# A change to a kernel

A Trainium2 kernel in Tile. Each change is traced through the code before it is run; then its result is given, and at the end why.

## The inputs

From the reference program:

~~~python
kernel_name = 'mk_flamingo_gated_d2_seqx_r4_493b93'
~~~

The reference program's inputs, by name, type and shape:

~~~text
x: float32 [4, 512, 512]
ctx_2048: float32 [4, 512, 512]
g_xattn: float32 [2]
g_ffn: float32 [2]
L0_xattn_wq: float32 [512, 512]
L0_xattn_bq: float32 [512]
L0_xattn_wkv: float32 [1024, 512]
L0_xattn_bkv: float32 [1024]
L0_xattn_wp: float32 [512, 512]
L0_xattn_bp: float32 [512]
L0_ffn_gate_w: float32 [512, 8]
L0_ffn_w1: float32 [8, 512, 448]
L0_ffn_w2: float32 [8, 448, 512]
L0_ffn_w3: float32 [8, 512, 448]
L0_ffn_sw1: float32 [512, 448]
L0_ffn_sw2: float32 [448, 512]
L0_ffn_sw3: float32 [512, 448]
L0_ffn_expert_bias: float32 [8]
L1_xattn_ln_w: float32 [512]
L1_xattn_ln_b: float32 [512]
L1_xattn_wq: float32 [2048, 512]
L1_xattn_wq_scale: float32 []
L1_xattn_q_in_scale: float32 [512]
L1_xattn_wqx: float32 [2048, 512]
L1_xattn_wqx_scale: float32 []
L1_xattn_qx_in_scale: float32 [512]
L1_xattn_wk: float32 [1024, 512]
L1_xattn_wk_scale: float32 []
L1_xattn_k_in_scale: float32 [512]
L1_xattn_wv: float32 [1024, 512]
L1_xattn_wv_scale: float32 []
L1_xattn_v_in_scale: float32 [512]
L1_xattn_w_kv_x: float32 [2048, 512]
L1_xattn_qln_w: float32 [128]
L1_xattn_qln_b: float32 [128]
L1_xattn_kln_w: float32 [128]
L1_xattn_kln_b: float32 [128]
L1_xattn_qxln_w: float32 [128]
L1_xattn_qxln_b: float32 [128]
L1_xattn_kxln_w: float32 [128]
L1_xattn_kxln_b: float32 [128]
L1_xattn_wproj: float32 [512, 4096]
L1_xattn_proj_w_scale: float32 []
L1_xattn_proj_in_scale: float32 []
L1_xattn_proj_smooth: float32 [4096]
L1_ffn_w_gate_up: float32 [2816, 512]
L1_ffn_w_down: float32 [512, 1408]
L1_ffn_norm_weight: float32 [512]
~~~

## The kernel

This version passes the check below. Parts that the changes do not touch are left out, as marked.

~~~python
import math
from contextlib import ExitStack
from functools import partial
import concourse.bass as bass
import concourse.tile as tile
from concourse import mybir
from concourse.bass import ts
from concourse.masks import make_identity
from concourse._compat import with_exitstack
F32 = mybir.dt.float32
BF = mybir.dt.bfloat16
F32R = mybir.dt.float32r
U16 = mybir.dt.uint16
I32 = mybir.dt.int32
AF = mybir.ActivationFunctionType
ALU = mybir.AluOpType
AX = mybir.AxisListType
PSUM = bass.MemoryType.PSUM
P = 128
B, S, D = 4, 512, 512
T = B * S
NT = T // P
TB = S // P
KC = D // P
EPS = 1e-5
MAGIC = 12582912.0
BIG = 3.0e38
H0, DH0 = 16, 32
E, HID, HC = 8, 448, 112
NHC = HID // HC
SLOTS = (2 * T + E * (P - 1)) // P
G, HPG, D1 = 8, 2, 128
FP8_MAX = 448.0
NP = G // 2
HP = 2 * HPG
F, FCH = 1408, 352
NF = F // P
_COLS = [
# ... lines 39 to 43 left out
_ROWS = [
# ... lines 45 to 47 left out
def _offsets(parts):
    out, at = {}, 0
    for name, n in parts:
        out[name] = (at, at + n)
        at += n
    return out, at
COLS, NCOLS = _offsets(_COLS)
ROWS, NROWS = _offsets(_ROWS)
class Kernel:
    def __init__(self, ctx, tc, a, out):
# ... lines 58 to 60 left out
        const = ctx.enter_context(tc.tile_pool(name="const", bufs=1))
        self.const = const
        self.small = ctx.enter_context(tc.tile_pool(name="small", bufs=4))
        self.x = const.tile([P, NT, D], F32, name="x_res")
        xv = a["x"].rearrange("(n p) d -> p n d", p=P)
        self.pcol = const.tile([P, NCOLS], F32, name="pcol_sb")
        self.rows = const.tile([P, NROWS], F32, name="rows_sb")
# ... lines 68 to 71 left out
        self.ident = const.tile([P, P], F32, name="ident")
        make_identity(nc, self.ident)
        self.identb = const.tile([P, P], BF, name="identb")
        nc.vector.tensor_copy(self.identb, self.ident)
        self.ones = const.tile([P, P], F32, name="ones")
        nc.gpsimd.memset(self.ones, 1.0)
        self.neghalf = const.tile([P, 8], F32, name="neghalf")
        nc.gpsimd.memset(self.neghalf, -0.5)
        self.tg = const.tile([P, 4], F32, name="tg")
        nc.scalar.activation(self.tg, self.row("gates"), AF.Tanh)
    def col(self, name):
        lo, hi = COLS[name]
        return self.pcol[:, lo:hi]
    def row(self, name):
        lo, hi = ROWS[name]
        return self.rows[:, lo:hi]
    def spread(self, pool, name):
        v = pool.tile([P, D], F32, name=f"{name}_sb")
        self.nc.sync.dma_start(v, self.a[name].partition_broadcast(P))
        return v
    def evac(self, out, in_):
        self.flip ^= 1
        if self.flip:
            self.nc.vector.tensor_copy(out, in_)
        else:
            self.nc.scalar.copy(out, in_)
    def rsqrt_eps(self, out, var, n):
        nc = self.nc
        ve = self.small.tile([P, n], F32, tag="ve")
        nc.vector.tensor_scalar(ve, var, EPS, None, ALU.add)
        nc.gpsimd.tensor_tensor(out, ve, self.neghalf[:, :n], ALU.pow)
    def layernorm(self, pairs):
        nc, n = self.nc, len(pairs)
        mv = self.small.tile([P, n, 2], F32, tag="ln_mv")
        for i, (_, src) in enumerate(pairs):
            st = self.small.tile([P, 6], F32, tag="ln_st")
            nc.vector.bn_stats(st, src)
            nc.vector.bn_aggr(mv[:, i, :], st)
        rstd = self.small.tile([P, n], F32, tag="ln_rstd")
# ... lines 111 to 115 left out
    def int8_scales(self, s, r, amax):
        nc = self.nc
        nc.vector.tensor_scalar(s, amax, 1.0 / 127.0, 1e-8, ALU.mult, ALU.max)
        nc.vector.reciprocal(r, s)
    def absmax(self, out, src):
        self.nc.vector.tensor_reduce(out, src, AX.X, ALU.max, apply_absolute_value=True)
    def round_codes(self, out, src, r, tmp):
        nc = self.nc
        nc.vector.tensor_scalar(tmp, src, r, MAGIC, ALU.mult, ALU.add)
        nc.vector.tensor_scalar(out, tmp, -MAGIC, None, ALU.add)
    def round_e4m3(self, out, y, e, c, t):
        nc = self.nc
        nc.vector.tensor_scalar(e, y.bitcast(U16), 0x7F80, None, ALU.bitwise_and)
        nc.vector.tensor_scalar(c, e.bitcast(BF), 2.0**-6, 1.5 * 2.0**20, ALU.max, ALU.mult)
        nc.gpsimd.tensor_tensor(t, y, c, ALU.add)
        nc.gpsimd.tensor_tensor(out, t, c, ALU.subtract)
    def normalised(self, hn, ps, heads, sq, ws=None, ws2=None):
        nc = self.nc
        nc.scalar.activation(sq, ps, AF.Square)
        ss = self.small.tile([P, heads], F32, tag="g_ss")
        nc.vector.tensor_reduce(ss, sq, AX.X, ALU.add)
        nc.vector.tensor_scalar(ss, ss, ws2 or 1.0 / D1, EPS, ALU.mult, ALU.add)
        rstd = self.small.tile([P, heads], F32, tag="g_rstd")
        nc.gpsimd.tensor_tensor(rstd, ss, self.neghalf[:, :heads], ALU.pow)
        if ws is not None:
            nc.vector.tensor_scalar(rstd, rstd, ws, None, ALU.mult)
        nc.vector.tensor_tensor(
            hn, ps, rstd[:, :, None].to_broadcast([P, heads, D1]), ALU.mult
        )
    def row_of(self, ps, vec):
        nc = self.nc
        diag = self.small.tile([P, P], F32, tag="diag")
        nc.gpsimd.tensor_scalar(diag, self.ident, vec, 1.0, ALU.mult, ALU.mult)
        nc.tensor.matmul(ps, lhsT=self.ones, rhs=diag, start=True, stop=True)
class Codes:
    def __init__(self, k, pool):
        nc = k.nc
        self.k, self.pool = k, pool
        lo, hi = COLS["q_in"][0], COLS["smooth"][1]
        self.rin = pool.tile([P, hi - lo], F32, name="r_in")
        nc.vector.reciprocal(self.rin, k.pcol[:, lo:hi])
    def place(self, i, dtype, name):
        return self.pool.tile([P, KC, S], dtype, tag=f"g_xq{i}", name=name)
    def tokens(self, b, new_xn, new_tmp, new_ps, pool):
        k, nc = self.k, self.k.nc
        xq = [self.place(i, F32R, f"g_xq{i}_{b}") for i in range(4)]
        got = {}
        def norm():
            xn = new_xn(b)
            k.layernorm([(xn[:, t, :], k.x[:, b * TB + t, :]) for t in range(TB)])
            k.layernorm([(xn[:, t, :], xn[:, t, :]) for t in range(TB)])
            got["xn"] = xn
        def codes(c):
            xn = got["xn"]
            pt = new_ps()
            for t in range(TB):
                nc.tensor.transpose(pt[:, ts(t, P)], xn[:, t, ts(c, P)], k.ident)
            lnT = new_tmp()
            nc.vector.tensor_scalar(
                lnT, pt, k.col("ln_w")[:, c : c + 1], k.col("ln_b")[:, c : c + 1],
                ALU.mult, ALU.add,
            )
            for i in range(4):
                j = i * KC + c
                fp8_codes(k, pool, new_tmp(), xq[i][:, c, :], lnT, self.rin[:, j : j + 1])
        return xq, [norm] + [partial(codes, c) for c in range(KC)]
class Line:
    def __init__(self):
        self.now, self.due, self.steps, self.every = 0, {}, [], 1
    def later(self, ticks, step):
        self.due.setdefault(self.now + ticks, []).append(step)
    def fill(self, steps, every):
        self.steps, self.every = list(steps), every
    def tick(self):
        for step in self.due.pop(self.now, []):
            step()
        if self.steps and self.now % self.every == 0:
            self.steps.pop(0)()
        self.now += 1
    def fill_all(self):
        while self.steps:
            self.steps.pop(0)()
    def drain(self):
        while self.due:
            self.tick()
def staggered(pairs):
    steps, last = [], None
    for first, second in pairs:
        steps.append(first)
        if last:
            steps.append(last)
        last = second
    return steps + [last]
def xattn_int8(k):
    nc, tc, a = k.nc, k.tc, k.a
    HG = KC
    with ExitStack() as ctx:
        wpool = ctx.enter_context(tc.tile_pool(name="a_w", bufs=1))
        p1 = ctx.enter_context(tc.tile_pool(name="a_1", bufs=1))
        p2 = ctx.enter_context(tc.tile_pool(name="a_2", bufs=2))
        p4 = ctx.enter_context(tc.tile_pool(name="a_4", bufs=4))
        p5 = ctx.enter_context(tc.tile_pool(name="a_5", bufs=5))
        p6 = ctx.enter_context(tc.tile_pool(name="a_6", bufs=6))
        dram = ctx.enter_context(
            tc.tile_pool(name="a_d", bufs=2, space=bass.MemoryType.DRAM)
        )
        ps_m = ctx.enter_context(tc.tile_pool(name="a_psm", bufs=2, space=PSUM))
        ps_s = ctx.enter_context(tc.tile_pool(name="a_pss", bufs=2, space=PSUM))
        ps_t = ctx.enter_context(tc.tile_pool(name="a_pst", bufs=2, space=PSUM))
        ps_o = ctx.enter_context(tc.tile_pool(name="a_pso", bufs=2, space=PSUM))
# ... lines 226 to 228 left out
        wkvT = wpool.tile([P, KC, 2 * D], F32, name="wkvT")
        nc.sync.dma_start(wkvT, a["wkvT"].rearrange("(c p) o -> p c o", p=P))
        ctxTs = {}
        def load_ctx(b):
            ctxTs[b] = p1.tile([P, KC, S], F32, tag="a_ctxT", name=f"a_ctxT{b}")
            nc.sync.dma_start(
                ctxTs[b], a["ctxT"][:, ts(b, S)].rearrange("(c p) t -> p c t", p=P)
            )
        load_ctx(0)
        zero = wpool.tile([P, D], F32, name="zero")
        nc.gpsimd.memset(zero, 0.0)
        k.slots = tc.dram_tile([SLOTS * P, D], F32, name="slots_in")
# ... lines 241 to 244 left out
        def coded_weight(name):
            am = k.small.tile([P, KC], F32, tag="w_am")
            ws = []
            for oc in range(KC):
                w = p6.tile([P, D], F32, tag="a_tmp", name=f"raw_{name}{oc}")
# ... lines 250 to 252 left out
            s = wpool.tile([P, KC], F32, name=f"s_{name}")
            r = k.small.tile([P, KC], F32, tag="w_r")
            k.int8_scales(s, r, am)
            codes = p1.tile([P, KC, D], BF, tag="a_xc", name=f"codes_{name}")
            for oc, w in enumerate(ws):
                k.round_codes(codes[:, oc, :], w, r[:, oc : oc + 1], w)
            wT = wpool.tile([P, KC, D], BF, name=f"T_{name}")
            for ic in range(KC):
                pt = ps_m.tile([P, D], BF, tag="ps_m", name=f"ptw_{name}{ic}")
# ... lines 262 to 267 left out
        bq = wpool.tile([P, KC], F32, name="bq_scaled")
        nc.vector.tensor_scalar(bq, k.col("bq"), scale, None, ALU.mult)
        wpT, sp = coded_weight("wp")
        pb = ps_m.tile([P, D], F32, tag="ps_m", name="sp_rows")
        for oc in range(KC):
            k.row_of(pb[:, ts(oc, P)], sp[:, oc : oc + 1])
        sp_row = wpool.tile([P, D], F32, name="sp_row")
        k.evac(sp_row, pb)
        def stacked(name, src, bias, order):
            hl = p2.tile([P, 2, S], F32R, tag="a_hl", name=f"hl_{name}")
# ... lines 278 to 281 left out
            by_half = dram.tile([P, 2, S], F32, tag="a_dhl", name=f"dhl_{name}")
            nc.sync.dma_start(by_half, hl.bitcast(F32))
            made = p2.tile([P, 4, S], F32R, tag=f"a_{name[0]}4", name=f"st_{name}")
# ... lines 285 to 290 left out
        def prepare(b):
            ctxT = ctxTs.pop(b)
            v = p2.tile([P, TB, D], F32, tag="a_v", name=f"a_v{b}")
            xc = p1.tile([P, TB, D], BF, tag="a_xc", name=f"a_xc{b}")
            xcT = p1.tile([P, KC, S], BF, tag="a_xcT", name=f"a_xcT{b}")
            sx = k.small.tile([P, TB], F32, tag="x_s", name=f"a_sx{b}")
            sx_row = p1.tile([P, S], F32, tag="a_sxrow", name=f"a_sxrow{b}")
            def codes():
                xns = [
                    p6.tile([P, D], F32, tag="a_tmp", name=f"a_xn{b}_{t}") for t in range(TB)
                ]
                k.layernorm([(xn, k.x[:, b * TB + t, :]) for t, xn in enumerate(xns)])
                am = k.small.tile([P, TB], F32, tag="x_am")
                for t, xn in enumerate(xns):
                    k.absmax(am[:, t : t + 1], xn)
                rx = k.small.tile([P, TB], F32, tag="x_r")
                k.int8_scales(sx, rx, am)
                for t, xn in enumerate(xns):
                    k.round_codes(xc[:, t, :], xn, rx[:, t : t + 1], xn)
            def value(t):
                pv = ps_m.tile([P, D], F32, tag="ps_m")
                for ic in range(KC):
                    nc.tensor.matmul(
                        pv, lhsT=ctxT[:, ic, ts(t, P)], rhs=wkvT[:, ic, D : 2 * D],
                        start=(ic == 0), stop=(ic == KC - 1),
                    )
                nc.vector.tensor_tensor(v[:, t, :], pv, bv, ALU.add)
            def turn(ic):
                pt = ps_m.tile([P, S], BF, tag="ps_m")
                for t in range(TB):
                    nc.tensor.transpose(pt[:, ts(t, P)], xc[:, t, ts(ic, P)], k.identb)
                k.evac(xcT[:, ic, :], pt)
            def scales():
                pb = ps_m.tile([P, S], F32, tag="ps_m")
                for t in range(TB):
                    k.row_of(pb[:, ts(t, P)], sx[:, t : t + 1])
                k.evac(sx_row, pb)
# ... lines 328 to 331 left out
        def heads(b, oc, of):
            ctxT, _, xcT, sx_row = of
            got = {}
            def key():
                pk = ps_m.tile([P, S], F32, tag="ps_m")
                for ic in range(KC):
                    nc.tensor.matmul(
                        pk, lhsT=wkvT[:, ic, ts(oc, P)], rhs=ctxT[:, ic, :],
                        start=(ic == 0), stop=(ic == KC - 1),
                    )
                got["k"] = stacked(
                    f"k{b}_{oc}", pk, k.col("bk")[:, oc : oc + 1], (0, 1, 0, 1)
                )
            def query():
                pq = ps_m.tile([P, S], F32, tag="ps_m")
                for ic in range(KC):
                    nc.tensor.matmul(
                        pq, lhsT=wqT[:, ic, ts(oc, P)], rhs=xcT[:, ic, :],
                        start=(ic == 0), stop=(ic == KC - 1),
                    )
                qs = p6.tile([P, S], F32, tag="a_tmp")
                nc.vector.scalar_tensor_tensor(
                    qs, pq, sq[:, oc : oc + 1], sx_row, ALU.mult, ALU.mult
                )
                got["q"] = stacked(f"q{b}_{oc}", qs, bq[:, oc : oc + 1], (0, 0, 1, 1))
            return got, [key, query]
        def attend(line, b, oc, qk, of, batch):
            v = of[1]
            if oc == 0:
                batch["sums"] = p2.tile([P, TB, H0], F32, tag="a_sums", name=f"a_sums{b}")
            sums = batch["sums"]
            oT = p5.tile([P, S], F32, tag="a_oT", name=f"a_oT{b}_{oc}")
            batch["oT", oc] = oT
            got = {}
            def scores(h, qt):
                pss = ps_s.tile([P, S], F32, tag="ps_s")
# ... lines 368 to 371 left out
                nm = k.small.tile([P, 1], F32, tag="nm")
                nc.vector.tensor_reduce(nm, pss, AX.X, ALU.max, negate=True)
                p = p4.tile([P, S], F32, tag="a_p")
# ... lines 375 to 379 left out
            def turn(h, qt):
                half = qt // 2
                if qt % 2 == 0:
                    got["pT", h, half] = p6.tile(
                        [P, TB, 2 * P], F32, tag="a_pT", name=f"a_pT{b}_{oc}_{h}_{half}"
                    )
                p = got.pop(("p", h, qt))
                pt = ps_t.tile([P, TB, P], F32, tag="ps_t")
                for c in range(TB):
                    nc.tensor.transpose(pt[:, c, :], p[:, ts(c, P)], k.ident)
                k.evac(got["pT", h, half][:, :, ts(qt % 2, P)], pt)
            def weigh(half):
                pTs = [got.pop(("pT", h, half)) for h in range(4)]
                po = ps_o.tile([P, 2 * P], F32, tag="ps_o")
                for c in range(TB):
                    for h in range(4):
                        nc.tensor.matmul(
                            po[ts(h, DH0)], lhsT=v[:, c, ts(oc * 4 + h, DH0)],
                            rhs=pTs[h][:, c, :], start=(c == 0), stop=(c == TB - 1),
                        )
                k.evac(oT[:, ts(half, 2 * P)], po)
            def codes(qt):
                pt = ps_m.tile([P, D], F32, tag="ps_m")
                for c in range(KC):
                    nc.tensor.transpose(pt[:, ts(c, P)], batch["oT", c][:, ts(qt, P)], k.ident)
                rs = k.small.tile([P, H0], F32, tag="a_rs")
                nc.vector.reciprocal(rs, sums[:, qt, :])
                o = p6.tile([P, D], F32, tag="a_tmp")
# ... lines 408 to 413 left out
                am = k.small.tile([P, 1], F32, tag="o_am")
                k.absmax(am, o)
                so = k.small.tile([P, 1], F32, tag="o_s")
                ro = k.small.tile([P, 1], F32, tag="o_r")
                k.int8_scales(so, ro, am)
                c8 = p2.tile([P, D], BF, tag="a_oc")
                k.round_codes(c8, o, ro, o)
                got["c8", qt] = c8, so
            def project(qt):
                c8, so = got.pop(("c8", qt))
                pt = ps_m.tile([P, D], BF, tag="ps_m")
                for c in range(KC):
                    nc.tensor.transpose(pt[:, ts(c, P)], c8[:, ts(c, P)], k.identb)
                c8T = p2.tile([P, D], BF, tag="a_ocT")
                k.evac(c8T, pt)
                pp = ps_m.tile([P, D], F32, tag="ps_m")
# ... lines 430 to 434 left out
                y = p6.tile([P, D], F32, tag="a_tmp")
# ... lines 436 to 450 left out
        line = Line()
        of, steps = prepare(0)
        qk, more = heads(0, 0, of)
        for step in steps + more:
            step()
        for b in range(B):
            batch = {}
            for oc in range(HG):
                now, now_of = qk, of
                if oc + 1 < HG:
                    qk, steps = heads(b, oc + 1, of)
                elif b + 1 < B:
                    load_ctx(b + 1)
                    of, steps = prepare(b + 1)
                    qk, more = heads(b + 1, 0, of)
                    steps = steps + more
                else:
                    steps = []
                line.fill(steps, 1)
# ... lines 470 to 472 left out
def moe(k, split, codes8, scratch):
    nc, tc, a = k.nc, k.tc, k.a
    with ExitStack() as ctx:
        p1 = ctx.enter_context(tc.tile_pool(name="m_1", bufs=1))
        p2 = ctx.enter_context(tc.tile_pool(name="m_2", bufs=2))
        p4 = ctx.enter_context(tc.tile_pool(name="m_4", bufs=5))
        p6 = ctx.enter_context(tc.tile_pool(name="m_6", bufs=6))
        ps = ctx.enter_context(tc.tile_pool(name="m_s", bufs=2))
        ps_m = ctx.enter_context(tc.tile_pool(name="m_psm", bufs=2, space=PSUM))
        ps_h = ctx.enter_context(tc.tile_pool(name="m_psh", bufs=4, space=PSUM))
        ps_o = ctx.enter_context(tc.tile_pool(name="m_pso", bufs=2, space=PSUM))
        rows_in = k.slots
        rows_out = tc.dram_tile([SLOTS * P, D], F32, name="slots_out")
        w13 = [p1.tile([P, KC, 2, HID], F32, name=f"m_w13_{j}") for j in range(2)]
        w2 = [p1.tile([HC, NHC, D], F32, name=f"m_w2_{j}") for j in range(2)]
        def load_shared():
            nc.sync.dma_start(w13[1], a["sw13"])
            nc.sync.dma_start(w2[1], a["sw2"])
        gw = p1.tile([P, KC, E], F32, name="gate_w")
        nc.sync.dma_start(gw, a["gate_w"].rearrange("(c p) e -> p c e", p=P))
        load_shared()
        def iota(shape, name, pattern):
            v = p1.tile(shape, F32, name=name)
            nc.gpsimd.iota(
                v, pattern=pattern, base=0, channel_multiplier=0,
                allow_small_or_imprecise_dtypes=True,
            )
            return v
        iota8 = iota([P, E], "iota8", [[1, E]])
        iota_s = iota([1, SLOTS], "iota_s", [[1, SLOTS]])
        before = p1.tile([P, P], F32, name="before")
# ... lines 504 to 507 left out
        csum = [p1.tile([P, 8 + NT, E], F32, name=f"csum{j}") for j in range(2)]
        esum = [p1.tile([P, 4 + E], F32, name=f"esum{j}") for j in range(2)]
# ... lines 510 to 513 left out
        lg = p1.tile([P, NT, E], F32, name="logits")
        for b in range(B):
            xn.append(p6.tile([P, TB, D], F32, tag="m_big", name=f"m_xn{b}"))
            xT.append(codes8.place(b, F32, f"m_xT{b}"))
        for b in range(B):
            k.layernorm([(xn[b][:, t, :], k.x[:, b * TB + t, :]) for t in range(TB)])
            for c in range(KC):
                pt = ps_m.tile([P, S], F32, tag="ps_m")
                for t in range(TB):
                    nc.tensor.transpose(pt[:, ts(t, P)], xn[b][:, t, ts(c, P)], k.ident)
                k.evac(xT[b][:, c, :], pt)
            pg = ps_m.tile([P, TB, E], F32, tag="ps_m")
# ... lines 526 to 532 left out
        def shared(b):
            h = p6.tile([HC, NHC, S], F32, tag="m_big", name=f"m_h{b}")
            for m in range(NHC):
                pu = ps_h.tile([HC, S], F32, tag="ps_h")
                pw = ps_h.tile([HC, S], F32, tag="ps_h")
                for half, pp in enumerate((pu, pw)):
                    for c in range(KC):
                        nc.tensor.matmul(
                            pp, lhsT=w13[1][:, c, half, ts(m, HC)], rhs=xT[b][:, c, :],
                            start=(c == 0), stop=(c == KC - 1),
                        )
                sl = p4.tile([P, S], F32, tag="m_row", name=f"m_sl{b}_{m}")
                nc.scalar.activation(sl[:HC], pu, AF.Silu)
                nc.vector.tensor_tensor(h[:, m, :], sl[:HC], pw, ALU.mult)
            for t in range(TB):
                po = ps_o.tile([P, D], F32, tag="ps_o")
                for m in range(NHC):
                    nc.tensor.matmul(
                        po, lhsT=h[:, m, ts(t, P)], rhs=w2[1][:, m, :],
                        start=(m == 0), stop=(m == NHC - 1),
                    )
                xt = k.x[:, b * TB + t, :]
                nc.vector.scalar_tensor_tensor(xt, po, k.tg[:, 2:3], xt, ALU.mult, ALU.add)
        def bc(col):
            return col[:, :, None].to_broadcast([P, NT, E])
        def by_expert(name):
            return p1.tile([P, NT, E], F32, name=name)
        def by_token(name):
            return p1.tile([P, NT], F32, name=name)
# ... lines 562 to 591 left out
        pt = ps_m.tile([P, 2, NT, E], F32, tag="ps_m", name="r_counts")
# ... lines 593 to 604 left out
        nt = p1.tile([P, E], F32, name="r_nt")
# ... lines 606 to 620 left out
        ends = p1.tile([1, SLOTS, E], F32, name="r_ends")
# ... lines 622 to 625 left out
        owner = p1.tile([1, SLOTS], F32, name="r_owner")
        nc.vector.tensor_reduce(owner, ends, AX.X, ALU.add)
        owners = p1.tile([1, SLOTS], I32, name="r_owners")
        nc.vector.tensor_scalar(owners, owner, E - 1.0, None, ALU.min)
        where, score = [], []
        for r, hot in enumerate(hots):
# ... lines 632 to 635 left out
            posi = p1.tile([P, NT], I32, name=f"r_posi{r}")
# ... lines 637 to 641 left out
            score.append(s)
        def at_rows(of, r, n):
            return bass.IndirectOffsetOnAxis(ap=where[r][:, n : n + 1], axis=0)
        scatters = []
        for n in range(NT):
            for r in range(2):
                row = p4.tile([P, D], F32, tag="m_row", name=f"m_row{n}_{r}")
                nc.vector.tensor_scalar(
                    row, xn[n // TB][:, n % TB, :], score[r][:, n : n + 1], None, ALU.mult
                )
                scatters.append(
                    nc.gpsimd.indirect_dma_start(rows_in, at_rows(where, r, n), row, None).ins
                )
                tc.declare_no_dep(scatters[-1], group="scatter", reason="rows are distinct")
                tc.add_to_no_dep_group("scatter", scatters[-1])
        for b in range(B):
            shared(b)
        got = {}
        def load(s):
            e = got["e", s] = nc.values_load(
                owners[:, s : s + 1], engines=(mybir.EngineType.SP,), min_val=0, max_val=E - 1,
                skip_runtime_bounds_check_because="it is at most E - 1 by construction",
            )
            got["new", s] = None if s < 2 else e != got["e", s - 2]
            nc.sync.dma_start(w13[s % 2], a["w13"][e], cond=got["new", s])
        def load_rows(s):
            work = p6.tile([P, 4, D], F32, tag="m_big", name=f"m_work{s}")
            rows = nc.scalar.dma_start(work[:, 0, :], rows_in[ts(s, P), :])
            for scatter in scatters:
                tc.add_manual_dep(
                    rows.ins, scatter.name,
                    mybir.DependencyInfo(mybir.DependencyClass.Sync, mybir.DependencyReason.DATA),
                    reason="any of them may write a row of the slot",
                )
            got["work", s] = work
        def load_down(s):
            nc.sync.dma_start(w2[s % 2], a["w2"][got["e", s]], cond=got["new", s])
        def turn_in(s):
            work = got["work", s]
            pt = ps_m.tile([P, KC, P], F32, tag="ps_m")
            for c in range(KC):
                nc.tensor.transpose(pt[:, c, :], work[:, 0, ts(c, P)], k.ident)
            k.evac(work[:, 1, :].rearrange("p (c t) -> p c t", c=KC), pt)
        def up(s):
            work, w = got["work", s], w13[s % 2]
            pu = ps_h.tile([P, HID], F32, tag="ps_h")
            pw = ps_h.tile([P, HID], F32, tag="ps_h")
            for c in range(KC):
                for half, pp in enumerate((pu, pw)):
                    nc.tensor.matmul(
                        pp, lhsT=work[:, 1, ts(c, P)], rhs=w[:, c, half, :],
                        start=(c == 0), stop=(c == KC - 1),
                    )
            nc.scalar.activation(work[:, 2, 0:HID], pu, AF.Silu)
            nc.vector.tensor_tensor(work[:, 2, 0:HID], work[:, 2, 0:HID], pw, ALU.mult)
        def turn_hidden(s):
            work = got["work", s]
            pt = ps_m.tile([P, NHC, P], F32, tag="ps_m")
            for m in range(NHC):
                nc.tensor.transpose(pt[:HC, m, :], work[:, 2, ts(m, HC)], k.ident)
            k.evac(work[:HC, 3, :].rearrange("p (c t) -> p c t", c=NHC), pt[:HC])
        def down(s):
            work, w = got.pop(("work", s)), w2[s % 2]
            po = ps_o.tile([P, D], F32, tag="ps_o")
            for m in range(NHC):
                nc.tensor.matmul(
                    po, lhsT=work[:HC, 3, ts(m, P)], rhs=w[:, m, :],
                    start=(m == 0), stop=(m == NHC - 1),
                )
            y = p4.tile([P, D], F32, tag="m_row", name=f"m_y{s}")
            nc.scalar.activation(y, po, AF.Copy, scale=k.tg[:, 2:3])
            nc.scalar.dma_start(rows_out[ts(s, P), :], y)
# ... lines 714 to 721 left out
        for s in range(SLOTS):
# ... lines 723 to 733 left out
            for _ in range(-(-len(split) // (SLOTS - s))):
                split.pop(0)(ps)
        ctxT = []
        for b in range(B):
            ctxT.append(p6.tile([P, KC, S], F32, tag="m_big", name=f"m_ctxT{b}"))
            nc.sync.dma_start(
                ctxT[b], a["ctxT"][:, ts(b, S)].rearrange("(c p) t -> p c t", p=P)
            )
        kaff = p1.tile([P, 2], F32, name="kx_affine")
        for j, name in enumerate(("kxln_w", "kxln_b")):
            nc.vector.tensor_scalar(
                kaff[:, j : j + 1], k.col(name), 1.0 / math.sqrt(D1), None, ALU.mult
            )
        def fetch(n):
            for r in range(2):
                y = p4.tile([P, D], F32, tag="m_row", name=f"m_got{n}_{r}")
                nc.gpsimd.indirect_dma_start(y, None, rows_out, at_rows(where, r, n))
                xt = k.x[:, n, :]
                nc.vector.tensor_tensor(xt, xt, y, ALU.add)
        def context(i):
            w = p6.tile([P, KC, 512], F32, tag="m_big", name=f"m_wx{i}")
            nc.sync.dma_start(w, a["w_kvx"][i])
            for c in range(KC):
                centred(k, w[:, c, 0:256], 2)
            for b in range(B):
                for t in range(TB):
                    pk = ps_h.tile([P, 2 * 2, D1], F32, tag="ps_h")
                    for c in range(KC):
                        nc.tensor.matmul(
                            pk, lhsT=ctxT[b][:, c, ts(t, P)], rhs=w[:, c, :],
                            start=(c == 0), stop=(c == KC - 1),
                        )
                    hn = p4.tile([P, 2, 2, D1], F32, tag="m_row", name=f"m_hn{i}_{b}_{t}")
                    k.normalised(hn[:, 0], pk[:, 0:2, :], 2, hn[:, 1])
                    kv = p4.tile([P, 2, 2, D1], F32, tag="m_row", name=f"m_kv{i}_{b}_{t}")
                    nc.scalar.copy(kv[:, 1], pk[:, 2:4, :])
                    pt = ps_m.tile([P, 2, P], F32, tag="ps_m")
                    for h in range(2):
                        nc.tensor.transpose(pt[:, h, :], hn[:, 0, h, :], k.ident)
                    nc.vector.tensor_scalar(
                        kv[:, 0], pt, kaff[:, 0:1], kaff[:, 1:2], ALU.mult, ALU.add
                    )
                    nc.sync.dma_start(scratch["kx"][b, i, t], kv)
                yield
        def new_xn(b):
            return p6.tile([P, TB, D], F32, tag="m_big", name=f"g_xn{b}")
        def new_tmp():
            return p4.tile([P, S], F32, tag="m_row", name="m_tmp")
        def new_ps():
            return ps_m.tile([P, S], F32, tag="ps_m", name="m_ps")
        for n in range(TB):
            fetch(n)
        first, steps = codes8.tokens(0, new_xn, new_tmp, new_ps, p2)
        rest = list(range(TB, NT))
        n = 0
        for i in range(NP):
            for _ in context(i):
                n += 1
                if n >= 3 and steps:
                    steps.pop(0)()
                elif rest:
                    for _ in range(2):
                        if rest:
                            fetch(rest.pop(0))
        return first
def centred(k, w, heads):
    nc = k.nc
    wv = w.rearrange("p (h d) -> p h d", d=D1)
    m = k.small.tile([P, heads], F32, tag="s_mean")
    nc.vector.tensor_reduce(m, wv, AX.X, ALU.add)
    nc.vector.tensor_scalar(m, m, -1.0 / D1, None, ALU.mult)
    nc.vector.tensor_tensor(wv, wv, m[:, :, None].to_broadcast([P, heads, D1]), ALU.add)
def split_weights(k):
    nc, tc, a = k.nc, k.tc, k.a
    s = {
        "q": tc.dram_tile([NP, P, KC, 2, 512], F32, name="s_q"),
        "qx": tc.dram_tile([NP, P, KC, 2, 512], F32, name="s_qx"),
        "kv": tc.dram_tile([NP, P, KC, 2, 512], F32, name="s_kv"),
        "kx": tc.dram_tile([B, NP, TB, P, 2, 2, D1], F32, name="s_kx"),
        "proj": tc.dram_tile([NP, 2, HP, P, 2, 512], F32, name="s_proj"),
    }
    def scaled(out, raw, name, c):
        nc.vector.tensor_scalar(out, raw, k.col(name)[:, c : c + 1], None, ALU.mult)
    def halves(pool, raw, to):
        hl = pool.tile([P, 2, 512], F32R, tag="s_hl")
        nc.scalar.copy(hl[:, 0, :], raw)
        nc.gpsimd.tensor_tensor(hl[:, 1, :], raw, hl[:, 0, :].bitcast(F32), ALU.subtract)
        nc.sync.dma_start(to, hl.bitcast(F32))
    def fetch(pool, of):
        raw = pool.tile([P, 512], F32, tag="s_raw")
        nc.sync.dma_start(raw, of)
        return raw
    def query(name, i, c, pool):
        raw = fetch(pool, a[f"w_{name}"][i, :, c, :])
        scaled(raw, raw, f"{name}_in", c)
        centred(k, raw, HP)
        halves(pool, raw, s[name][i, :, c])
    def key_value(i, c, pool):
        raw = fetch(pool, a["w_kv"][i, :, c, :])
        scaled(raw[:, 0:256], raw[:, 0:256], "k_in", c)
        scaled(raw[:, 256:512], raw[:, 256:512], "v_in", c)
        centred(k, raw[:, 0:256], 2)
        halves(pool, raw, s["kv"][i, :, c])
    def project(i, src, h, pool):
        halves(pool, fetch(pool, a["w_proj"][i, src, h]), s["proj"][i, src, h])
    steps = []
# ... lines 840 to 845 left out
def xattn_fp8(k, scratch, codes8, sources):
    nc, tc, a = k.nc, k.tc, k.a
    with ExitStack() as ctx:
        p1 = ctx.enter_context(tc.tile_pool(name="g_1", bufs=1))
        p2 = ctx.enter_context(tc.tile_pool(name="g_2", bufs=2))
        p3 = ctx.enter_context(tc.tile_pool(name="g_3", bufs=3))
        p4 = ctx.enter_context(tc.tile_pool(name="g_4", bufs=4))
        p5 = ctx.enter_context(tc.tile_pool(name="g_5", bufs=5))
        p6 = ctx.enter_context(tc.tile_pool(name="g_6", bufs=6))
        ps_p = ctx.enter_context(tc.tile_pool(name="g_psp", bufs=2, space=PSUM))
        ps_s = ctx.enter_context(tc.tile_pool(name="g_pss", bufs=2, space=PSUM))
        ps_t = ctx.enter_context(tc.tile_pool(name="g_pst", bufs=2, space=PSUM))
        ps_o = ctx.enter_context(tc.tile_pool(name="g_pso", bufs=2, space=PSUM))
        scale = 1.0 / math.sqrt(D1)
        rin = codes8.rin
        ws, ws2 = {}, {}
        for name in ("wq_s", "wqx_s", "wk_s"):
            ws[name] = k.row(name)
            ws2[name] = p1.tile([P, 1], F32, name=f"{name}2")
            nc.vector.tensor_tensor(ws2[name], ws[name], ws[name], ALU.mult)
            nc.vector.tensor_scalar(ws2[name], ws2[name], 1.0 / D1, None, ALU.mult)
        gain = p1.tile([P, 1], F32, name="out_gain")
        nc.vector.tensor_tensor(gain, k.row("pin_s"), k.row("pw_s"), ALU.mult)
        nc.vector.tensor_tensor(gain, gain, k.tg[:, 1:2], ALU.mult)
        kaff = p1.tile([P, 2], F32, name="k_affine")
        for i, name in enumerate(("kln_w", "kln_b")):
            nc.vector.tensor_scalar(kaff[:, i : i + 1], k.col(name), scale, None, ALU.mult)
        def new_xn(b):
            return p3.tile([P, TB, D], F32, tag="g_pT", name=f"g_xn{b}")
        def new_tmp():
            return p5.tile([P, S], F32, tag="g_tmp", name="g_tmp")
        def new_ps():
            return ps_p.tile([P, S], F32, tag="ps_p", name="g_ps")
        def tokens(b):
            return codes8.tokens(b, new_xn, new_tmp, new_ps, p2)
        def load_w(source, i, tag):
            made = []
            for c in range(KC):
                w = p6.tile([P, 2, 512], F32R, tag="g_w", name=f"g_w{source}{tag}_{c}")
                nc.sync.dma_start(w.bitcast(F32), scratch[source][i, :, c])
                made.append(w)
            return made
        def normalised(ps, heads, w_scale, hn):
            sq = p5.tile([P, heads, D1], F32, tag="g_tmp")
            k.normalised(hn, ps, heads, sq, ws[w_scale], ws2[w_scale])
        def project_in(b, i, src, sources):
            tag = f"{b}_{i}_{src}"
            qT = p2.tile([P, HP, S], F32, tag="g_qT", name=f"g_qT{tag}")
            kT = p2.tile([P, 2, S], F32, tag="g_kT", name=f"g_kT{tag}")
            v = p2.tile([P, TB, 2 * D1], F32, tag="g_v", name=f"g_v{tag}")
            got = {}
            def multiply_q(t):
                if t == 0:
                    got["q"] = load_w("qx" if src else "q", i, tag)
                pq = ps_p.tile([P, HP, D1], F32, tag="ps_p")
# ... lines 901 to 907 left out
                hn = p5.tile([P, HP, D1], F32, tag="g_tmp")
                normalised(pq, HP, "wqx_s" if src else "wq_s", hn)
                got["hq", t] = hn
            def turn_q(t):
                hn = got.pop(("hq", t))
                pt = ps_t.tile([P, HP, P], F32, tag="ps_t")
                for h in range(HP):
                    nc.tensor.transpose(pt[:, h, :], hn[:, h, :], k.ident)
                n = "qxln" if src else "qln"
                nc.scalar.activation(
                    qT[:, :, ts(t, P)], pt, AF.Identity,
                    scale=k.col(f"{n}_w"), bias=k.col(f"{n}_b"),
                )
            def multiply_kv(t):
                pk = ps_p.tile([P, 2 * 2, D1], F32, tag="ps_p")
# ... lines 923 to 933 left out
                hn = p5.tile([P, 2, D1], F32, tag="g_tmp")
# ... lines 935 to 938 left out
            def turn_k(t):
                hn = got.pop(("hk", t))
                pt = ps_t.tile([P, 2, P], F32, tag="ps_t")
                for h in range(2):
                    nc.tensor.transpose(pt[:, h, :], hn[:, h, :], k.ident)
                nc.vector.tensor_scalar(
                    kT[:, :, ts(t, P)], pt, kaff[:, 0:1], kaff[:, 1:2], ALU.mult, ALU.add
                )
# ... lines 947 to 960 left out
        def attend(line, b, i, src, qkv):
# ... lines 962 to 964 left out
            for h in range(HP):
                w = p4.tile([P, 2, 512], F32R, tag="g_wp", name=f"g_wp{b}_{i}_{src}_{h}")
                nc.sync.dma_start(w.bitcast(F32), scratch["proj"][i, src, h])
                wp.append(w)
            def scores(n, h, qt):
                pss = ps_s.tile([P, S], F32, tag="ps_s")
# ... lines 971 to 973 left out
                nm = k.small.tile([P, 1], F32, tag="nm")
                nc.vector.tensor_reduce(nm, pss, AX.X, ALU.max, negate=True)
                p = p3.tile([P, S], F32, tag="g_p")
                sm = k.small.tile([P, 1], F32, tag="g_sm")
                nc.scalar.activation(p, pss, AF.Exp, bias=nm, accum_out=sm)
                rs = k.small.tile([P, 1], F32, tag="g_rs")
# ... lines 980 to 982 left out
            def turn(n, h, qt):
                if qt == 0:
                    got["pT"] = p3.tile([P, TB, S], F32, tag="g_pT", name=f"g_pT{b}_{i}_{src}_{h}")
                p = got.pop(n)
                pt = ps_t.tile([P, TB, P], F32, tag="ps_t")
                for c in range(TB):
                    nc.tensor.transpose(pt[:, c, :], p[:, ts(c, P)], k.ident)
                k.evac(got["pT"][:, :, ts(qt, P)], pt)
                if qt == TB - 1:
                    got["full", h] = got.pop("pT")
            def weigh(h):
                pT = got.pop(("full", h))
                po = ps_o.tile([P, S], F32, tag="ps_o")
                for c in range(TB):
                    nc.tensor.matmul(
                        po, lhsT=v[:, c, ts(h // HPG, D1)], rhs=pT[:, c, :],
                        start=(c == 0), stop=(c == TB - 1),
                    )
                cq = p5.tile([P, S], F32R, tag="g_cq", name=f"g_cq{b}_{i}_{src}{h}")
                j = 4 * KC + src * G * HPG + i * HP + h
                fp8_codes(k, p2, new_tmp(), cq, po, rin[:, j : j + 1])
                codes.append(cq)
            def project_out(t):
                po = ps_o.tile([P, D], F32, tag="ps_o")
                for h, cq in enumerate(codes):
                    for half in range(2):
                        nc.tensor.matmul(
                            po, lhsT=cq[:, ts(t, P)], rhs=wp[h][:, half, :],
                            start=(h == 0 and half == 0), stop=(h == HP - 1 and half == 1),
                        )
                xt = k.x[:, b * TB + t, :]
                nc.vector.scalar_tensor_tensor(xt, po, gain, xt, ALU.mult, ALU.add)
# ... lines 1015 to 1024 left out
        line = Line()
        qkv, steps = project_in(0, 0, 0, sources)
        for step in steps:
# ... lines 1028 to 1041 left out
def fp8_codes(k, pool, t, out, src, r):
    nc = k.nc
    y = pool.tile([P, S], BF, tag="f_y")
    nc.vector.tensor_scalar(y, src, r, FP8_MAX, ALU.mult, ALU.min)
    nc.vector.tensor_scalar(y, y, -FP8_MAX, None, ALU.max)
    e = pool.tile([P, S], U16, tag="f_e")
    c = pool.tile([P, S], BF, tag="f_c")
    k.round_e4m3(out, y, e, c, t)
def ffn_ternary(k):
    nc, tc, a = k.nc, k.tc, k.a
    out = k.out.rearrange("(n p) d -> p n d", p=P)
    with ExitStack() as ctx:
        p1 = ctx.enter_context(tc.tile_pool(name="f_1", bufs=1))
        p2 = ctx.enter_context(tc.tile_pool(name="f_2", bufs=2))
        ps_t = ctx.enter_context(tc.tile_pool(name="f_pst", bufs=2, space=PSUM))
        ps_g = ctx.enter_context(tc.tile_pool(name="f_psg", bufs=4, space=PSUM))
        ps_o = ctx.enter_context(tc.tile_pool(name="f_pso", bufs=2, space=PSUM))
        norm_w = k.spread(p1, "norm_w")
        def ternary(name, n, cols):
            codes = p1.tile([P, n, cols], BF, name=f"codes_{name}")
            inv = p1.tile([P, 1], F32, name=f"inv_{name}")
            part = p1.tile([P, n], F32, name=f"part_{name}")
            raws = []
            for i in range(n):
                w = p1.tile([P, cols], F32, tag=f"raw_{name}{i}", name=f"raw_{name}{i}")
# ... lines 1067 to 1071 left out
            tot = p1.tile([P, 1], F32, name=f"tot_{name}")
            nc.vector.tensor_reduce(tot, part, AX.X, ALU.add)
            pm = ps_o.tile([P, 1], F32, tag="ps_o")
            nc.tensor.matmul(pm, lhsT=k.ones, rhs=tot, start=True, stop=True)
            mean = p1.tile([P, 1], F32, name=f"mean_{name}")
# ... lines 1077 to 1079 left out
            sc = p1.tile([P, 1], F32, name=f"sc_{name}")
# ... lines 1081 to 1089 left out
        inv_dg = p1.tile([P, 1], F32, name="inv_dg")
        nc.vector.tensor_tensor(inv_dg, inv_d, k.tg[:, 3:4], ALU.mult)
        def token_codes(codes, src, tmp, gain, tag):
            am = k.small.tile([P, 1], F32, tag=f"{tag}_am")
            k.absmax(am, src)
            r = k.small.tile([P, 1], F32, tag=f"{tag}_r")
            nc.vector.tensor_scalar(am, am, 1e-5, None, ALU.max)
            nc.vector.reciprocal(r, am)
            nc.vector.tensor_scalar(r, r, 127.0, None, ALU.mult)
            dq = k.small.tile([P, 1], F32, tag=f"{tag}_dq")
            nc.vector.reciprocal(dq, r)
            nc.vector.tensor_tensor(dq, dq, gain, ALU.mult)
            k.round_codes(codes, src, r, tmp)
            return dq
        def enter(n):
            xt = k.x[:, n, :]
            xn = p2.tile([P, D], F32, tag="t_xn")
            k.layernorm([(xn, xt)])
            sqr = p2.tile([P, D], F32, tag="t_sq")
            ms = k.small.tile([P, 1], F32, tag="t_ms")
            nc.scalar.activation(sqr, xn, AF.Square, accum_out=ms)
            nc.vector.tensor_scalar(ms, ms, 1.0 / D, None, ALU.mult)
            rr = k.small.tile([P, 1], F32, tag="t_rr")
            k.rsqrt_eps(rr, ms, 1)
            nc.vector.scalar_tensor_tensor(xn, xn, rr, norm_w, ALU.mult, ALU.mult)
            xc = p2.tile([P, D], BF, tag="t_xc")
            dq = token_codes(xc, xn, sqr, inv_g, "tx")
            pt = ps_t.tile([P, D], BF, tag="ps_t")
            for c in range(KC):
                nc.tensor.transpose(pt[:, ts(c, P)], xc[:, ts(c, P)], k.identb)
            xcT = p2.tile([P, D], BF, tag="t_xcT")
            k.evac(xcT, pt)
            return xcT, dq
        def widen(xcT, dq):
            hid = p2.tile([P, F], F32, tag="t_hid")
            for j in range(F // FCH):
                pg = ps_g.tile([P, FCH], F32, tag="ps_g")
                pu = ps_g.tile([P, FCH], F32, tag="ps_g")
# ... lines 1128 to 1133 left out
                gt = p2.tile([P, FCH], F32, tag="t_gt")
                nc.scalar.activation(gt, pg, AF.Relu, scale=dq)
                ut = p2.tile([P, FCH], F32, tag="t_ut")
                nc.vector.scalar_tensor_tensor(ut, pu, dq, gt, ALU.mult, ALU.mult)
                nc.gpsimd.tensor_tensor(hid[:, ts(j, FCH)], ut, gt, ALU.mult)
            tmp = p2.tile([P, F], F32, tag="t_tmp")
            hc = p2.tile([P, F], BF, tag="t_hc")
            dq2 = token_codes(hc, hid, tmp, inv_dg, "th")
            return hc, dq2
        def leave(n, hc, dq2):
            xt = k.x[:, n, :]
            hcT = p2.tile([P, NF, P], BF, tag="t_hcT")
            for f0, f1 in ((0, 8), (8, NF)):
                pt = ps_t.tile([P, f1 - f0, P], BF, tag="ps_t")
# ... lines 1148 to 1150 left out
            po = ps_o.tile([P, D], F32, tag="ps_o")
# ... lines 1152 to 1156 left out
            y = p2.tile([P, D], F32, tag="t_y")
# ... lines 1158 to 1169 left out
def kernel_body(ctx: ExitStack, tc: tile.TileContext, a: dict, out: bass.AP):
    k = Kernel(ctx, tc, a, out)
    xattn_int8(k)
    scratch, split = split_weights(k)
    with tc.tile_pool(name="codes", bufs=1) as pool:
        codes8 = Codes(k, pool)
        first = moe(k, split, codes8, scratch)
        xattn_fp8(k, scratch, codes8, first)
    ffn_ternary(k)
# ... lines 1179 to 1182 left out
    def cols(v, n):
        return v.reshape(n, P).T
# ... lines 1185 to 1202 left out
    rows = np.concatenate([row[name].reshape(-1) for name, _ in _ROWS])
    def lin(w):
        return w.reshape(NP, -1, KC, P).transpose(0, 3, 2, 1)
    def up(w1, w3):
        w = np.stack([w1, w3], axis=-2)
        return np.moveaxis(w.reshape(*w.shape[:-3], KC, P, 2, HID), -4, -3)
    def down(w):
        return np.moveaxis(w.reshape(*w.shape[:-2], NHC, HC, D), -3, -2)
# ... lines 1211 to 1232 left out
def kernel(**inputs):
# ... lines 1234 to 1238 left out
    for name, v in arrays.items():
        t = nc.dram_tensor(name, v.shape, mybir.dt.from_np(v.dtype), kind="ExternalInput")
        a[name[3:-5]] = t.ap()
    out = nc.dram_tensor("out_0_dram", (T, D), F32, kind="ExternalOutput").ap()
# ... lines 1243 to 1247 left out
~~~

## The check

Each version is built for the chip and then run in the instruction-level simulator with its race detector on. The run must end, and the outputs must be finite and agree with the reference within bounds. A version can fail by a data race, a semaphore race, a deadlock, NaN or inf, wrong values, a read of memory that it has not written, or a refusal by the build. The simulator fills memory that was never written with NaN and refuses most reads of bytes that still belong to an earlier tile. Tile gives a tile its slot at its first write; tiles of one tag take their slots in the order in which the code first writes them, while other ready work may be reordered; a deadlock over slots is found when the kernel is built. The race detector takes semaphore waits and drains, with what follows from them, as order. Queue order serves between TensorE's matmuls and transposes, except in the row-tile case below; on another engine it does not order a compute instruction's write after an earlier compute instruction's read, whatever the distance. It also counts as data races, when nothing orders them, two engines on one PSUM bank and 32-partition quadrant, reads included; two matmuls from different row tiles of one tiling mode into one bank and quadrant; and two Pool instructions in which different Q7 cores both read or both write the same 16 partitions, the cores being counted from each operand's start partition. A wait on an engine's compute instruction covers its earlier compute instructions. Most reads of SBUF or PSUM bytes last written under another tensor's name are refused, padding included.

## Change 1, to the kernel above

~~~diff
--- before.py
+++ after.py
@@ -475,7 +475,7 @@
     with ExitStack() as ctx:
         p1 = ctx.enter_context(tc.tile_pool(name="m_1", bufs=1))
         p2 = ctx.enter_context(tc.tile_pool(name="m_2", bufs=2))
-        p4 = ctx.enter_context(tc.tile_pool(name="m_4", bufs=5))
+        p4 = ctx.enter_context(tc.tile_pool(name="m_4", bufs=7))
         p6 = ctx.enter_context(tc.tile_pool(name="m_6", bufs=6))
         ps = ctx.enter_context(tc.tile_pool(name="m_s", bufs=2))
         ps_m = ctx.enter_context(tc.tile_pool(name="m_psm", bufs=2, space=PSUM))
@@ -530,6 +530,7 @@
                         start=(c == 0), stop=(c == KC - 1),
                     )
             k.evac(lg[:, ts(b, TB), :], pg)
+        silus = []
         def shared(b):
             h = p6.tile([HC, NHC, S], F32, tag="m_big", name=f"m_h{b}")
             for m in range(NHC):
@@ -542,7 +543,7 @@
                             start=(c == 0), stop=(c == KC - 1),
                         )
                 sl = p4.tile([P, S], F32, tag="m_row", name=f"m_sl{b}_{m}")
-                nc.scalar.activation(sl[:HC], pu, AF.Silu)
+                silus.append(nc.scalar.activation(sl[:HC], pu, AF.Silu).ins)
                 nc.vector.tensor_tensor(h[:, m, :], sl[:HC], pw, ALU.mult)
             for t in range(TB):
                 po = ps_o.tile([P, D], F32, tag="ps_o")
@@ -673,6 +674,13 @@
                     mybir.DependencyInfo(mybir.DependencyClass.Sync, mybir.DependencyReason.DATA),
                     reason="any of them may write a row of the slot",
                 )
+            tc.add_manual_dep(
+                rows.ins, silus[B * NHC - NHC - 1].name,
+                mybir.DependencyInfo(
+                    mybir.DependencyClass.NoSync, mybir.DependencyReason.SCHED_ONLY
+                ),
+                reason="order of ScalarE's queue",
+            )
             got["work", s] = work
         def load_down(s):
             nc.sync.dma_start(w2[s % 2], a["w2"][got["e", s]], cond=got["new", s])
@@ -750,31 +758,36 @@
                 nc.gpsimd.indirect_dma_start(y, None, rows_out, at_rows(where, r, n))
                 xt = k.x[:, n, :]
                 nc.vector.tensor_tensor(xt, xt, y, ALU.add)
-        def context(i):
+        def context_weights(i):
             w = p6.tile([P, KC, 512], F32, tag="m_big", name=f"m_wx{i}")
             nc.sync.dma_start(w, a["w_kvx"][i])
             for c in range(KC):
                 centred(k, w[:, c, 0:256], 2)
-            for b in range(B):
-                for t in range(TB):
-                    pk = ps_h.tile([P, 2 * 2, D1], F32, tag="ps_h")
-                    for c in range(KC):
-                        nc.tensor.matmul(
-                            pk, lhsT=ctxT[b][:, c, ts(t, P)], rhs=w[:, c, :],
-                            start=(c == 0), stop=(c == KC - 1),
-                        )
-                    hn = p4.tile([P, 2, 2, D1], F32, tag="m_row", name=f"m_hn{i}_{b}_{t}")
-                    k.normalised(hn[:, 0], pk[:, 0:2, :], 2, hn[:, 1])
-                    kv = p4.tile([P, 2, 2, D1], F32, tag="m_row", name=f"m_kv{i}_{b}_{t}")
-                    nc.scalar.copy(kv[:, 1], pk[:, 2:4, :])
-                    pt = ps_m.tile([P, 2, P], F32, tag="ps_m")
-                    for h in range(2):
-                        nc.tensor.transpose(pt[:, h, :], hn[:, 0, h, :], k.ident)
-                    nc.vector.tensor_scalar(
-                        kv[:, 0], pt, kaff[:, 0:1], kaff[:, 1:2], ALU.mult, ALU.add
+            return w
+        def context(i, b, t, w):
+            got = []
+            def multiply():
+                pk = ps_h.tile([P, 2 * 2, D1], F32, tag="ps_h")
+                for c in range(KC):
+                    nc.tensor.matmul(
+                        pk, lhsT=ctxT[b][:, c, ts(t, P)], rhs=w[:, c, :],
+                        start=(c == 0), stop=(c == KC - 1),
                     )
-                    nc.sync.dma_start(scratch["kx"][b, i, t], kv)
-                yield
+                hn = p4.tile([P, 2, 2, D1], F32, tag="m_row", name=f"m_hn{i}_{b}_{t}")
+                k.normalised(hn[:, 0], pk[:, 0:2, :], 2, hn[:, 1])
+                kv = p4.tile([P, 2, 2, D1], F32, tag="m_row", name=f"m_kv{i}_{b}_{t}")
+                nc.scalar.copy(kv[:, 1], pk[:, 2:4, :])
+                got.extend((hn, kv))
+            def turn():
+                hn, kv = got
+                pt = ps_m.tile([P, 2, P], F32, tag="ps_m")
+                for h in range(2):
+                    nc.tensor.transpose(pt[:, h, :], hn[:, 0, h, :], k.ident)
+                nc.vector.tensor_scalar(
+                    kv[:, 0], pt, kaff[:, 0:1], kaff[:, 1:2], ALU.mult, ALU.add
+                )
+                nc.sync.dma_start(scratch["kx"][b, i, t], kv)
+            return multiply, turn
         def new_xn(b):
             return p6.tile([P, TB, D], F32, tag="m_big", name=f"g_xn{b}")
         def new_tmp():
@@ -785,16 +798,22 @@
             fetch(n)
         first, steps = codes8.tokens(0, new_xn, new_tmp, new_ps, p2)
         rest = list(range(TB, NT))
-        n = 0
+        w = context_weights(0)
+        pairs = []
         for i in range(NP):
-            for _ in context(i):
-                n += 1
-                if n >= 3 and steps:
+            for b in range(B):
+                pairs += [context(i, b, t, w) for t in range(TB)]
+            if i + 1 < NP:
+                w = context_weights(i + 1)
+        for n, step in enumerate(staggered(pairs)):
+            step()
+            if n % 8 == 7:
+                if n >= 3 * 8 and steps:
                     steps.pop(0)()
-                elif rest:
-                    for _ in range(2):
-                        if rest:
-                            fetch(rest.pop(0))
+                for _ in range(2 if n < 3 * 8 else 1):
+                    if rest:
+                        fetch(rest.pop(0))
+        assert not steps and not rest
         return first
 def centred(k, w, heads):
     nc = k.nc
~~~

### Trace

**Step 1. The hunks in order.**
- `m_4` goes from `bufs=5` to `bufs=7`: tag `m_row`, [P, 512] F32, 2 KiB a slot, 4 KiB more per partition.
- `silus = []` is added, and each Silu's instruction is recorded in it.
- `load_rows` gains a `NoSync` edge from the row DMA to `silus[B * NHC - NHC - 1]`.
- `context(i)` splits into `context_weights(i)` (tag `m_big`, 6 slots of 8 KiB, filled by DMA and centred) and `context(i, b, t, w)`, which returns `multiply` (tags `ps_h`, `m_row`) and `turn` (tags `ps_m`, `m_row`).
- The driver builds `pairs` for all `i`, then runs `staggered(pairs)`, with `fetch` and the token steps in between.

**Step 2. Pool size.** The growth is 2 x 2048 = 4096 bytes. `_COLS`, `_ROWS` and the pieces of the router are left out, so no full total can be formed. The large visible parts are:
- `x_res` 32 KiB
- `m_big` 48 KiB
- `w13` 2 x 14 KiB = 28 KiB
- `w2` 16 KiB
- `m_row` 14 KiB
- the `g_xq` places 32 KiB
- `m_s` 12 KiB
- `m_2` with `f_y`, `f_e`, `f_c` 6 KiB

These come to 188 KiB against about 208 KiB usable. Small tiles come on top, and nothing printed brings them over the limit.

**Step 3. Does the new edge point at something that exists, and forward in time?** B is 4 and NHC is 448 // 112 = 4, so the index is 16 - 4 - 1 = 11, the last Silu of `shared(2)`. `for b in range(B): shared(b)` runs before `load_rows` is defined, so `silus` has 16 entries. Both ends are on ScalarE's queue: `nc.scalar.activation` and `nc.scalar.dma_start`. The Silu depends only on `xT[2]`, `w13[1]` and earlier tiles, never on a slot's rows. The edge carries no data, because the scatter edges with `Sync` remain. No cycle arises here.

**Step 4. Bindings in the closures.** Is `w` late-bound? `context(i, b, t, w)` takes it as an argument, so pairs 0 to 15 hold `m_wx0` and pairs 16 to 31 hold `m_wx1`. `got` is local to each call, and `multiply` extends it before `turn` unpacks it, since `staggered` gives first0, first1, second0, first2, second1 and so on. `hn[:, 1]` receives the Square and `hn[:, 0]` the product before the transposes. `kv[:, 1]` is copied and `kv[:, 0]` computed before the DMA. The operands are legal: GpSimd touches no PSUM, and the transposes write F32 from F32.

**Step 5. When are the weights written?** `w = context_weights(0)` runs first. The `for i in range(NP)` loop only collects closures, yet it calls `context_weights(i + 1)` for i = 0, 1, 2, with NP = 4. That function issues its DMA at once: `nc.sync.dma_start(w, a["w_kvx"][i])`. So the first writes of `m_big` in code order are `m_ctxT0`..`m_ctxT3`, `m_wx0`, `m_wx1`, `m_wx2`, `m_wx3`, and only then `g_xn0`, inside `norm`.

**Step 6. Slots by hand.** The four `ctxT` tiles are read by `multiply` for every `i`, including i = 3, so they hold four slots until near the end. `m_wx0` and `m_wx1` take the other two.
- `m_wx2` must wait for `m_wx0`, released by the matmuls of pairs 0..15.
- `m_wx3` must wait for `m_wx1`, released by pairs 16..31.
- `g_xn0` comes after `m_wx3` and then needs another release: `m_wx2` after pair 47, or a `ctxT` later still.

Is `m_wx2` alone a deadlock? No. Its blocked DMA does not stop pairs 0..15, which are ready work that may go ahead. The question becomes what sits between those pairs in other tags.

**Step 7. The driver's trips.** Multiply p (p >= 1) is at n = 2p - 1, and turn p at n = 2p + 2 until the end.
- n = 7, 15: two fetches each.
- n = 23: `n >= 24` is false, two fetches.
- n = 31: `norm` and one fetch. `norm` writes `g_xn0`.
- n = 39: multiply 20, then `codes(0)` and one fetch.
- n = 47, 55, 63: `codes(1)`..`codes(3)`.

The fetches number 6 by n = 23, then 1 at each of six more trips for the remaining 6 of `rest`. There are 128 steps and 16 trips, so the assert holds.

**Step 8. What does `codes(0)` hold up?** It takes `pt = new_ps()` (tag `ps_m`), written by `nc.tensor.transpose(pt[:, ts(t, P)], xn[:, t, ts(c, P)], k.ident)`, which reads `g_xn0`. Then `lnT = new_tmp()` is an `m_row` tile first written from `pt`. Tiles of one tag are first written in code order, so every `m_row` tile written after n = 39, `m_hn` of pair 21 included, gets its first write after `lnT`.

**Step 9. Can pairs 21..31 finish without it?** Their matmuls use `ps_h`, 4 slots. The `pk` of pairs 21..24 may be filled. Each is freed only after `k.normalised(hn[:, 0], pk[:, 0:2, :], 2, hn[:, 1])`, which writes `hn`, an `m_row` tile behind `lnT`. So pair 25's `pk` gets no slot, and pairs 25..31 never multiply. `m_wx1` is never released.

The cycle closes: `lnT` needs `g_xn0`; `g_xn0` comes after `m_wx3`; `m_wx3` needs `m_wx1`'s slot; that needs pair 31's matmul; that needs the `hn` of pair 21, which is behind `lnT`. Seven `m_row` slots do not help, as the block is one of order. `ps_m` forms a second chain: the turns after n = 39 stand behind the `pt` of `codes(0)`.

**Step 10. Could an earlier tile free a sixth slot?** The six slots counted are the whole pool, with all `m_work`, `m_h` and `m_xn` tiles assumed released already. `ctxT[0]` is read by pairs 48..51, later still. The cycle does not depend on reordering or on left-out lines.

**Step 11. Remaining places.** The `scratch["kx"]` writes keep the indices `[b, i, t]`, each written once. `fetch` is the same instruction sequence as before. No race is seen there.

**Step 12. Weighing.** The manual edge, the bindings and the counts close. The eager weight loads put `m_wx1`..`m_wx3` ahead of `g_xn0` in a six-slot tag, while the token codes stand in `m_row` before the pairs that would free those slots. That cycle holds on every schedule, and scheduling meets it before anything can run. The forecast is a slot deadlock found at build.

Verdict before the run: it deadlocks (chance of passing: 4 in 100).

### Result

The version deadlocked.

~~~text
DeadlockException: Deadlock detected!
Tile m_wx3_8776 (needed by I-8777, InstDMACopy from kernel.py::763) is waiting for a slot of tag 'm_big' of pool 'm_6' (bufs=6); all of that tag's slots are held by m_ctxT0_8667, m_ctxT1_8669, m_ctxT2_8671, m_ctxT3_8673, m_wx1_8740, m_wx2_8758.
Tile pk_9516 (needed by I-9517, InstMatmult from kernel.py::772) is waiting for a slot of tag 'ps_h' of pool 'm_psh' (bufs=4); all of that tag's slots are held by pk_9379, pk_9399, pk_9419, pk_9439.
If the tiles on a line above must be live at the same time, raise bufs= for their tag or give some of them another tag.
  line 1262, in kernel: with tile.TileContext(nc) as tc:
~~~

## Trying a fix

Steps 5, 6, 8 and 9 found this. `m_wx3_8776` waits behind `m_ctxT0` to `m_ctxT3`, `m_wx1`, `m_wx2`, all six of `m_big`; `pk_9516` finds the four `ps_h` slots held. A repair must write each `m_wx` tile when its first pair multiplies, behind the token steps already run.

~~~diff
--- before.py
+++ after.py
@@ -765,7 +765,10 @@
                 centred(k, w[:, c, 0:256], 2)
             return w
-        def context(i, b, t, w):
+        def context(i, b, t, weights):
             got = []
             def multiply():
+                if b == 0 and t == 0:
+                    weights[i] = context_weights(i)
+                w = weights[i]
                 pk = ps_h.tile([P, 2 * 2, D1], F32, tag="ps_h")
                 for c in range(KC):
@@ -799,11 +802,9 @@
         first, steps = codes8.tokens(0, new_xn, new_tmp, new_ps, p2)
         rest = list(range(TB, NT))
-        w = context_weights(0)
+        weights = {}
         pairs = []
         for i in range(NP):
             for b in range(B):
-                pairs += [context(i, b, t, w) for t in range(TB)]
-            if i + 1 < NP:
-                w = context_weights(i + 1)
+                pairs += [context(i, b, t, weights) for t in range(TB)]
         for n, step in enumerate(staggered(pairs)):
             step()
~~~

`m_wx1` now takes the sixth slot at n = 31, `g_xn0` then takes that of `m_wx0`, whose last matmul is at n = 29. `m_wx2` at n = 63 follows pair 31 at n = 61, and `m_wx3` comes later still. In `m_row`, two staggered pairs hold four slots, and `lnT` with one temporary makes six of seven. The risk left is a fault behind the deadlock; none shows in the printed lines. Chance of passing: 90 in 100.

The patched version passed the check.

The run confirms that with the later weight tiles written inside `multiply` the slots suffice and SBUF holds seven `m_row` slots; the patched version was not run on a chip. The patch cures the fault. It gives up loading weights ahead of their first pair in code order. The cause's "must write each `m_wx` tile when its first pair multiplies" is too strong: `m_wx1` may come earlier, while `m_wx2` and `m_wx3` only have to follow `g_xn0`.

## Why change 1 failed

The deciding rule is given with the check: tiles of one tag are first written in the order in which the code writes them. A slot wait is therefore safe only if the reads that release a slot do not themselves stand behind the waiting tile, through any tag.

Before the change, `context(i)` was a generator. It wrote its weight tile when reached, and `norm` ran at its third `yield`, before the second weight tile was written.

On a chip. The build stops while the instructions are being ordered, so no program exists and nothing reaches a chip.

The trace in hindsight. Steps 5 to 9 decided it, and they hold. The result bears out step 10's assumption that the earlier `m_work`, `m_h` and `m_xn` tiles are released, since none is among the holders. The link through `lnT` in `m_row` is not printed in the message; it is read from the code.

Step 2 rested partly on left-out lines. The patched version keeps `bufs=7` for `m_4` and passes, so the total fits. It also keeps the manual edge of step 3 and the split closures of step 4, and neither stopped it.

To carry over. When a loop that did work is turned into one that only collects closures, check which calls in it still write tiles at once, and recount the first-write order of each tag against the steps that free its slots, following the chain through the other tags those steps share.
